# A change to a kernel

A Trainium2 kernel in Tile. Each change is traced through the code before it is run; then its result is given, and at the end why.

## The inputs

From the reference program:

~~~python
kernel_name = 'mk_rec_standalone_d1_rec_9f20fc'
def setup_inputs(seed: int = 0):
    np.random.seed(seed)
    _w = jnp.asarray
    def _rec_inputs():
        import jax
        import jax.numpy as jnp
        _rk = jax.random.key(seed)
        r_sparse_embedding = -9.29491e-06 + 0.100016 * jax.random.normal(jax.random.fold_in(_rk, 1), (1024, 39, 64), jnp.float32)
        return r_sparse_embedding
    r_sparse_embedding = _rec_inputs()
    def _L0_rec_setup():
        import jax, jax.numpy as jnp
        import numpy as np
        B, F, E = (2048, 39, 64)
        HID = [64, 64, 64]
        def _cin_layer(Xk, X0, W, b):
            O = W.shape[0]
            Hk, Fdim = (Xk.shape[1], X0.shape[1])
            Wr = W.reshape(O, Hk, Fdim)
            return jnp.einsum('bhe,bfe,ohf->boe', Xk, X0, Wr) + b[None, :, None]
        key = jax.random.key(seed)
        ks = jax.random.split(key, 10)
        x = jax.random.normal(ks[0], (B, F, E), dtype=jnp.float32) * 0.1
        in0, in12 = (F * F, F * HID[0])
        W0 = jax.random.normal(ks[1], (HID[0], in0), dtype=jnp.float32) * 0.02
        b0 = jnp.zeros((HID[0],), dtype=jnp.float32)
        W1 = jax.random.normal(ks[2], (HID[1], in12), dtype=jnp.float32) * 0.02
        b1 = jnp.zeros((HID[1],), dtype=jnp.float32)
        W2 = jax.random.normal(ks[3], (HID[2], in12), dtype=jnp.float32) * 0.02
        b2 = jnp.zeros((HID[2],), dtype=jnp.float32)
        fc_w = jax.random.normal(ks[4], (1, sum(HID)), dtype=jnp.float32) * 0.05
        fc_b = jnp.zeros((1,), dtype=jnp.float32)
        return {'sparse_embedding': x, 'W0': W0, 'b0': b0, 'W1': W1, 'b1': b1, 'W2': W2, 'b2': b2, 'fc_w': fc_w, 'fc_b': fc_b}
    _L0_rec_all = _L0_rec_setup()
    _L0_rec_in = {k: v for k, v in _L0_rec_all.items() if k in ('W0', 'b0', 'W1', 'b1', 'W2', 'b2', 'fc_w', 'fc_b', )}
    del _L0_rec_all
    return {
        "r_sparse_embedding": r_sparse_embedding,
        "L0_rec_W0": _L0_rec_in["W0"],
        "L0_rec_b0": _L0_rec_in["b0"],
        "L0_rec_W1": _L0_rec_in["W1"],
        "L0_rec_b1": _L0_rec_in["b1"],
        "L0_rec_W2": _L0_rec_in["W2"],
        "L0_rec_b2": _L0_rec_in["b2"],
        "L0_rec_fc_w": _L0_rec_in["fc_w"],
        "L0_rec_fc_b": _L0_rec_in["fc_b"],
    }
~~~

## The kernel

This version passes the check below.

~~~python
from contextlib import ExitStack
import concourse.bass as bass
import concourse.tile as tile
from concourse import mybir
from concourse._compat import with_exitstack
F32 = mybir.dt.float32
AF = mybir.ActivationFunctionType
ALU = mybir.AluOpType
AX = mybir.AxisListType
B, F, E, H = 1024, 39, 64, 64
FH = F * H
NG = 3
K = NG * F
STEP = (0, 15, 9, 6)
BASE = (0, 3, 5, 20)
LAST = 11
PAIRS = ((0, 1), (0, 2), (1, 2), (0, 3), (1, 3), (2, 3))
NCHUNK = len(PAIRS) + 1
MM = 512
SUB = 1024
BLK = 2048
BB = BLK // E
SB = SUB // E
NBLK = B // BB
FW = 2 * F
FX = FW + 2
_dist = sorted(
    min(d % F, -d % F)
    for i, k in PAIRS
    for j in range(NG)
    for d in [(STEP[k] - STEP[i]) * j + BASE[k] - BASE[i]]
)
assert sorted(_dist + [LAST]) == list(range(1, F // 2 + 1))
assert max(2 * s + b for s, b in zip(STEP, BASE)) < F
def rows(t, first, steps, n):
    base = t[:]
    width = base.ap[-1][1] if len(base.ap) == 2 else n
    ap = [[s * width, k] for s, k in steps] + [[1, n]]
    return bass.AP(base.tensor, base.offset + first * width, ap)
@with_exitstack
def cin_kernel(ctx: ExitStack, tc: tile.TileContext, x, w0t, b0, w1, b1, w2, b2, fc_w, fc_b, out):
    nc = tc.nc
    PSUM = bass.MemoryType.PSUM
    DRAM = bass.MemoryType.DRAM
    const = ctx.enter_context(tc.tile_pool(name="const", bufs=1))
    dram = ctx.enter_context(tc.tile_pool(name="dram", bufs=1, space=DRAM))
    xds = ctx.enter_context(tc.tile_pool(name="xds", bufs=4, space=DRAM))
    stage = ctx.enter_context(tc.tile_pool(name="stage", bufs=3))
    rolls = ctx.enter_context(tc.tile_pool(name="rolls", bufs=2))
    prods = ctx.enter_context(tc.tile_pool(name="prods", bufs=4))
    work = ctx.enter_context(tc.tile_pool(name="work", bufs=2))
    psum = ctx.enter_context(tc.tile_pool(name="psum", bufs=4, space=PSUM))
    ctx.enter_context(tc.manual_schedule())
    q = []
    for i in range(2):
        qt = const.tile([K, BLK], F32, name=f"q{i}")
        nc.gpsimd.memset(qt, 1.0)
        q.append(qt)
    xv = x.rearrange("b f e -> f b e")
    xs, xd, r = {}, {}, {}
    def load(n):
        xs[n] = stage.tile([F, BLK], F32, name="xs", tag="xs")
        nc.sync.dma_start(
            xs[n].rearrange("p (b e) -> p b e", e=E), xv[:, n * BB : (n + 1) * BB, :]
        )
    def store(n):
        xd[n] = xds.tile([FW, BLK], F32, name="xd", tag="xd")
        nc.sync.dma_start(xd[n][0:F], xs[n])
        nc.sync.dma_start(xd[n][F:FW], xs[n])
    def roll(n):
        r[n] = [rolls.tile([K, BLK], F32, name=f"r{i}", tag=f"r{i}") for i in range(4)]
        for i in range(4):
            nc.sync.dma_start(r[n][i], rows(xd[n], BASE[i], [(1, F), (STEP[i], NG)], BLK))
        qt = q[n % 2]
        nc.sync.dma_start(qt[0:K:NG], xd[n][LAST : LAST + F])
        nc.sync.dma_start(qt[1:K:NG], xd[n][0:F])
    w2s = const.tile([H, FH], F32, name="w2s")
    nc.sync.dma_start(w2s, w2)
    fc = const.tile([H, 3], F32, name="fc")
    nc.scalar.dma_start(fc, fc_w.rearrange("o (l h) -> h (o l)", h=H))
    w1s = const.tile([H, FH], F32, name="w1s")
    nc.scalar.dma_start(w1s, w1)
    wide0 = dram.tile([FW * FW, H], F32, name="wide0")
    wide0v = wide0.rearrange("(b a) h -> b (a h)", a=FW)
    w0v = w0t.rearrange("b a h -> b (a h)")
    for i in range(2):
        for k in range(2):
            nc.gpsimd.dma_start(
                wide0v[i * F : (i + 1) * F, k * F * H : (k + 1) * F * H], w0v
            )
    bias = const.tile([H, 2], F32, name="bias")
    nc.scalar.dma_start(bias[:, 0:1], b1.rearrange("(h o) -> h o", o=1))
    nc.scalar.dma_start(bias[:, 1:2], b2.rearrange("(h o) -> h o", o=1))
    b0s = const.tile([128, 1], F32, name="b0s")
    nc.scalar.dma_start(b0s[H:128], b0.rearrange("(h o) -> h o", o=1))
    fcb = const.tile([1, 1], F32, name="fcb")
    nc.scalar.dma_start(fcb, fc_b.rearrange("(p o) -> p o", o=1))
    load(0)
    store(0)
    load(1)
    roll(0)
    wa = const.tile([K, NCHUNK, 2 * H], F32, name="wa")
    wb = const.tile([K, NCHUNK, 2 * H], F32, name="wb")
    nc.vector.memset(wa[:, NCHUNK - 1, :], 0.0)
    nc.vector.memset(wb[:, NCHUNK - 1, :], 0.0)
    wfin = const.tile([H + F, 1], F32, name="wfin")
    nc.vector.memset(wfin[0:H], 1.0)
    fc2 = const.tile([H, 32], F32, name="fc2")
    nc.vector.tensor_copy(fc2, fc[:, 2:3].to_broadcast([H, 32]))
    v2 = const.tile([H, FX], F32, name="v2")
    nc.vector.tensor_copy(v2[:, FW:FX], fc[:, 1:2].to_broadcast([H, 2]))
    n8 = 8 * F
    pv = psum.tile([128, 2, MM], F32, name="pv", tag="po")
    for half in range(2):
        for t in range(4):
            g = 4 * half + t
            nc.tensor.matmul(
                pv[32 * t : 32 * t + 32, half, 0:n8],
                fc2,
                w2s[:, g * n8 : (g + 1) * n8],
                start=True,
                stop=True,
            )
    vrow = const.tile([128, 2, n8], F32, name="vrow")
    for half in range(2):
        nc.vector.tensor_copy(vrow[:, half], pv[:, half, 0:n8])
        nc.scalar.dma_start(v2[32 * half : 32 * half + 32, 0:F], vrow[0:128:32, half])
    nc.vector.tensor_copy(v2[:, F:FW], v2[:, 0:F])
    w1v = w1s.rearrange("o (h f) -> o f h", f=F)
    wide = dram.tile([FX * FW, H], F32, name="wide")
    widev = wide.rearrange("(b a) h -> b (a h)", a=FW)
    for g in range(5):
        f0, f1 = 8 * g, min(8 * g + 8, F)
        n = (f1 - f0) * H
        pt = psum.tile([128, SUB], F32, name="pt", tag="po")
        nc.tensor.matmul(pt[0:FX, :n], v2, w1v[:, f0:f1, :], start=True, stop=True)
        part = const.tile([FX, MM], F32, name=f"part{g}")
        nc.vector.tensor_copy(part[:, :n], pt[0:FX, :n])
        for k in range(2):
            nc.scalar.dma_start(widev[:, (k * F + f0) * H : (k * F + f1) * H], part[:, :n])
    def gather(engine, dst, table, i, k, cols):
        first = BASE[k] * FW + BASE[i]
        steps = [(FW + 1, F), (STEP[k] * FW + STEP[i], NG)]
        engine.dma_start(dst[:, cols], rows(table, first, steps, H))
    def line(engine, dst, table, j, cols, first, step):
        engine.dma_start(dst[j:K:NG, NCHUNK - 1, cols], rows(table, first, [(step, F)], H))
    tcol, wcol = slice(0, H), slice(H, 2 * H)
    for c, (i, k) in enumerate(PAIRS):
        gather(nc.gpsimd, wa[:, c], wide0, i, k, wcol)
        gather(nc.gpsimd, wb[:, c], wide0, k, i, wcol)
    line(nc.gpsimd, wa, wide0, 0, wcol, LAST * FW, FW + 1)
    line(nc.gpsimd, wb, wide0, 0, wcol, LAST, FW + 1)
    line(nc.gpsimd, wa, wide0, 1, wcol, 0, FW + 1)
    for c, (i, k) in enumerate(PAIRS):
        gather(nc.scalar, wa[:, c], wide, i, k, tcol)
        gather(nc.sync, wb[:, c], wide, k, i, tcol)
    line(nc.scalar, wa, wide, 0, tcol, LAST * FW, FW + 1)
    line(nc.sync, wb, wide, 0, tcol, LAST, FW + 1)
    line(nc.scalar, wa, wide, 1, tcol, 0, FW + 1)
    line(nc.sync, wa, wide, 2, tcol, FW * FW, 1)
    store(1)
    pc = psum.tile([128, SUB], F32, name="pc", tag="po")
    nc.tensor.matmul(pc[0:F, 0:1], v2[:, 0:F], bias[:, 0:1], start=True, stop=True)
    nc.tensor.matmul(pc[0:1, MM : MM + 1], bias[:, 0:1], fc[:, 1:2], start=True, stop=False)
    nc.tensor.matmul(pc[0:1, MM : MM + 1], bias[:, 1:2], fc[:, 2:3], start=False, stop=True)
    nc.scalar.copy(wfin[H : H + F], pc[0:F, 0:1])
    kfin = const.tile([1, 1], F32, name="kfin")
    nc.scalar.activation(kfin, pc[0:1, MM : MM + 1], AF.Identity, bias=fcb, scale=float(E))
    sums = const.tile([H + F, B], F32, name="sums")
    po, g = {}, {}
    def product(n, c):
        a, b = (r[n][PAIRS[c][0]], r[n][PAIRS[c][1]]) if c < len(PAIRS) else (r[n][0], q[n % 2])
        p = prods.tile([K, BLK], F32, name="p", tag="p")
        nc.vector.tensor_tensor(p, a, b, ALU.mult)
        return p
    def multiply(n, c, p):
        if c == 0:
            po[n] = [psum.tile([128, SUB], F32, name="po", tag="po") for _ in range(BLK // SUB)]
        for m in range(BLK // MM):
            nc.tensor.matmul(
                po[n][m // 2][:, bass.ts(m % 2, MM)],
                wa[:, c, :],
                p[:, bass.ts(m, MM)],
                start=(c == 0),
                stop=(c == NCHUNK - 1),
            )
    def fields(n):
        g[n] = []
        for h in range(BLK // SUB):
            gt = work.tile([H + F, SUB], F32, name="g", tag="g")
            nc.scalar.copy(gt[H : H + F], xs[n][:, bass.ts(h, SUB)])
            g[n].append(gt)
    def finish(n):
        x1 = []
        for h in range(BLK // SUB):
            t = work.tile([H, SUB], F32, name="x1", tag="x1")
            nc.scalar.activation(t, po[n][h][H:128, :], AF.Identity, bias=b0s[H:128])
            x1.append(t)
        for h in range(BLK // SUB):
            gt = g[n][h]
            nc.vector.scalar_tensor_tensor(
                gt[0:H], po[n][h][0:H, :], fc[:, 0:1], x1[h], ALU.add, ALU.mult
            )
            b_at = n * BB + h * SB
            nc.vector.tensor_reduce(
                sums[:, b_at : b_at + SB], gt.rearrange("p (b e) -> p b e", e=E), AX.X, ALU.add
            )
    for n in range(NBLK):
        if n + 1 < NBLK:
            roll(n + 1)
        if n + 2 < NBLK:
            load(n + 2)
            store(n + 2)
        for c in range(NCHUNK):
            p = product(n, c)
            if n == 0:
                nc.vector.tensor_tensor(wa[:, c], wa[:, c], wb[:, c], ALU.add)
            multiply(n, c, p)
            if n > 0 and c == 3:
                finish(n - 1)
        fields(n)
    finish(NBLK - 1)
    y = const.tile([1, B], F32, name="y")
    for m in range(B // MM):
        py = psum.tile([128, SUB], F32, name="py", tag="po")
        nc.tensor.matmul(py[0:1, 0:MM], wfin, sums[:, bass.ts(m, MM)], start=True, stop=True)
        nc.scalar.activation(y[:, bass.ts(m, MM)], py[0:1, 0:MM], AF.Identity, bias=kfin)
    nc.sync.dma_start(out.rearrange("b o -> o b"), y)
def kernel(
    r_sparse_embedding,
    L0_rec_W0,
    L0_rec_b0,
    L0_rec_W1,
    L0_rec_b1,
    L0_rec_W2,
    L0_rec_b2,
    L0_rec_fc_w,
    L0_rec_fc_b,
):
    import numpy as np
    import concourse.bacc as bacc
    from concourse.bass_utils import run_bass_kernel_spmd
    ins = {
        "x": r_sparse_embedding,
        "w0t": np.asarray(L0_rec_W0).reshape(H, F, F).transpose(2, 1, 0),
        "b0": L0_rec_b0,
        "w1": L0_rec_W1,
        "b1": L0_rec_b1,
        "w2": L0_rec_W2,
        "b2": L0_rec_b2,
        "fc_w": L0_rec_fc_w,
        "fc_b": L0_rec_fc_b,
    }
    nc = bacc.Bacc("TRN2", target_bir_lowering=False, num_devices=1)
    arrays, args = {}, []
    for name, a in ins.items():
        a = np.ascontiguousarray(a)
        arrays[f"in_{name}"] = a
        args.append(
            nc.dram_tensor(f"in_{name}", a.shape, mybir.dt.from_np(a.dtype), kind="ExternalInput").ap()
        )
    args.append(nc.dram_tensor("out_y", (B, 1), F32, kind="ExternalOutput").ap())
    with tile.TileContext(nc) as tc:
        cin_kernel(tc, *args)
    r = run_bass_kernel_spmd(nc, [arrays], core_ids=[0])
    return r.results[0]["out_y"]
~~~

## The check

Each version is built for the chip and then run in the instruction-level simulator with its race detector on. The run must end, and the outputs must be finite and agree with the reference within bounds. A version can fail by a data race, a semaphore race, a deadlock, NaN or inf, wrong values, a read of memory that it has not written, or a refusal by the build. The simulator fills memory that was never written with NaN and refuses most reads of bytes that still belong to an earlier tile. Tile gives a tile its slot at its first write; tiles of one tag take their slots in the order in which the code first writes them, while other ready work may be reordered; a deadlock over slots is found when the kernel is built.

## Change 1, to the kernel above

~~~diff
--- before.py
+++ after.py
@@ -44,23 +44,17 @@
     DRAM = bass.MemoryType.DRAM
     const = ctx.enter_context(tc.tile_pool(name="const", bufs=1))
     dram = ctx.enter_context(tc.tile_pool(name="dram", bufs=1, space=DRAM))
-    xds = ctx.enter_context(tc.tile_pool(name="xds", bufs=4, space=DRAM))
-    stage = ctx.enter_context(tc.tile_pool(name="stage", bufs=3))
+    xds = ctx.enter_context(tc.tile_pool(name="xds", bufs=5, space=DRAM))
+    stage = ctx.enter_context(tc.tile_pool(name="stage", bufs=4))
     rolls = ctx.enter_context(tc.tile_pool(name="rolls", bufs=2))
     prods = ctx.enter_context(tc.tile_pool(name="prods", bufs=4))
-    work = ctx.enter_context(tc.tile_pool(name="work", bufs=2))
     psum = ctx.enter_context(tc.tile_pool(name="psum", bufs=4, space=PSUM))
     ctx.enter_context(tc.manual_schedule())
-    q = []
-    for i in range(2):
-        qt = const.tile([K, BLK], F32, name=f"q{i}")
-        nc.gpsimd.memset(qt, 1.0)
-        q.append(qt)
     xv = x.rearrange("b f e -> f b e")
     xs, xd, r = {}, {}, {}
-    def load(n):
+    def load(n, engine):
         xs[n] = stage.tile([F, BLK], F32, name="xs", tag="xs")
-        nc.sync.dma_start(
+        engine.dma_start(
             xs[n].rearrange("p (b e) -> p b e", e=E), xv[:, n * BB : (n + 1) * BB, :]
         )
     def store(n):
@@ -74,98 +68,99 @@
         qt = q[n % 2]
         nc.sync.dma_start(qt[0:K:NG], xd[n][LAST : LAST + F])
         nc.sync.dma_start(qt[1:K:NG], xd[n][0:F])
-    w2s = const.tile([H, FH], F32, name="w2s")
-    nc.sync.dma_start(w2s, w2)
+    wa = const.tile([K, NCHUNK, 2 * H], F32, name="wa")
+    wb = const.tile([K, NCHUNK, 2 * H], F32, name="wb")
     fc = const.tile([H, 3], F32, name="fc")
-    nc.scalar.dma_start(fc, fc_w.rearrange("o (l h) -> h (o l)", h=H))
-    w1s = const.tile([H, FH], F32, name="w1s")
-    nc.scalar.dma_start(w1s, w1)
+    fc2 = const.tile([H, 32], F32, name="fc2")
+    v2 = const.tile([H, FX], F32, name="v2")
+    bias = const.tile([H, 2], F32, name="bias")
+    b0s = const.tile([128, 1], F32, name="b0s")
+    fcb = const.tile([1, 1], F32, name="fcb")
+    wfin = const.tile([H + F, 1], F32, name="wfin")
+    kfin = const.tile([1, 1], F32, name="kfin")
+    q = [const.tile([K, BLK], F32, name=f"q{i}") for i in range(2)]
     wide0 = dram.tile([FW * FW, H], F32, name="wide0")
     wide0v = wide0.rearrange("(b a) h -> b (a h)", a=FW)
-    w0v = w0t.rearrange("b a h -> b (a h)")
-    for i in range(2):
-        for k in range(2):
-            nc.gpsimd.dma_start(
-                wide0v[i * F : (i + 1) * F, k * F * H : (k + 1) * F * H], w0v
-            )
-    bias = const.tile([H, 2], F32, name="bias")
-    nc.scalar.dma_start(bias[:, 0:1], b1.rearrange("(h o) -> h o", o=1))
-    nc.scalar.dma_start(bias[:, 1:2], b2.rearrange("(h o) -> h o", o=1))
-    b0s = const.tile([128, 1], F32, name="b0s")
-    nc.scalar.dma_start(b0s[H:128], b0.rearrange("(h o) -> h o", o=1))
-    fcb = const.tile([1, 1], F32, name="fcb")
-    nc.scalar.dma_start(fcb, fc_b.rearrange("(p o) -> p o", o=1))
-    load(0)
-    store(0)
-    load(1)
-    roll(0)
-    wa = const.tile([K, NCHUNK, 2 * H], F32, name="wa")
-    wb = const.tile([K, NCHUNK, 2 * H], F32, name="wb")
-    nc.vector.memset(wa[:, NCHUNK - 1, :], 0.0)
-    nc.vector.memset(wb[:, NCHUNK - 1, :], 0.0)
-    wfin = const.tile([H + F, 1], F32, name="wfin")
-    nc.vector.memset(wfin[0:H], 1.0)
-    fc2 = const.tile([H, 32], F32, name="fc2")
-    nc.vector.tensor_copy(fc2, fc[:, 2:3].to_broadcast([H, 32]))
-    v2 = const.tile([H, FX], F32, name="v2")
-    nc.vector.tensor_copy(v2[:, FW:FX], fc[:, 1:2].to_broadcast([H, 2]))
-    n8 = 8 * F
-    pv = psum.tile([128, 2, MM], F32, name="pv", tag="po")
-    for half in range(2):
-        for t in range(4):
-            g = 4 * half + t
-            nc.tensor.matmul(
-                pv[32 * t : 32 * t + 32, half, 0:n8],
-                fc2,
-                w2s[:, g * n8 : (g + 1) * n8],
-                start=True,
-                stop=True,
-            )
-    vrow = const.tile([128, 2, n8], F32, name="vrow")
-    for half in range(2):
-        nc.vector.tensor_copy(vrow[:, half], pv[:, half, 0:n8])
-        nc.scalar.dma_start(v2[32 * half : 32 * half + 32, 0:F], vrow[0:128:32, half])
-    nc.vector.tensor_copy(v2[:, F:FW], v2[:, 0:F])
-    w1v = w1s.rearrange("o (h f) -> o f h", f=F)
     wide = dram.tile([FX * FW, H], F32, name="wide")
     widev = wide.rearrange("(b a) h -> b (a h)", a=FW)
-    for g in range(5):
-        f0, f1 = 8 * g, min(8 * g + 8, F)
-        n = (f1 - f0) * H
-        pt = psum.tile([128, SUB], F32, name="pt", tag="po")
-        nc.tensor.matmul(pt[0:FX, :n], v2, w1v[:, f0:f1, :], start=True, stop=True)
-        part = const.tile([FX, MM], F32, name=f"part{g}")
-        nc.vector.tensor_copy(part[:, :n], pt[0:FX, :n])
-        for k in range(2):
-            nc.scalar.dma_start(widev[:, (k * F + f0) * H : (k * F + f1) * H], part[:, :n])
+    prep = tc.tile_pool(name="prep", bufs=1)
+    with prep as prep:
+        w2s = prep.tile([H, FH], F32, name="w2s")
+        w1s = prep.tile([H, FH], F32, name="w1s")
+        nc.sync.dma_start(w2s, w2)
+        nc.scalar.dma_start(fc, fc_w.rearrange("o (l h) -> h (o l)", h=H))
+        nc.scalar.dma_start(w1s, w1)
+        load(0, nc.sync)
+        w0v = w0t.rearrange("b a h -> b (a h)")
+        for i in range(2):
+            for k in range(2):
+                engine = nc.scalar if i else nc.gpsimd
+                engine.dma_start(wide0v[i * F : (i + 1) * F, k * F * H : (k + 1) * F * H], w0v)
+        nc.scalar.dma_start(bias[:, 0:1], b1.rearrange("(h o) -> h o", o=1))
+        nc.scalar.dma_start(bias[:, 1:2], b2.rearrange("(h o) -> h o", o=1))
+        nc.scalar.dma_start(b0s[H:128], b0.rearrange("(h o) -> h o", o=1))
+        nc.scalar.dma_start(fcb, fc_b.rearrange("(p o) -> p o", o=1))
+        for qt in q:
+            nc.gpsimd.memset(qt, 1.0)
+        store(0)
+        roll(0)
+        nc.vector.memset(wa[:, NCHUNK - 1, :], 0.0)
+        nc.vector.memset(wb[:, NCHUNK - 1, :], 0.0)
+        nc.vector.memset(wfin[0:H], 1.0)
+        nc.vector.tensor_copy(fc2, fc[:, 2:3].to_broadcast([H, 32]))
+        nc.vector.tensor_copy(v2[:, FW:FX], fc[:, 1:2].to_broadcast([H, 2]))
+        n8 = 8 * F
+        pv = psum.tile([128, 2, MM], F32, name="pv", tag="po")
+        vrow = prep.tile([128, 2, n8], F32, name="vrow")
+        for half in range(2):
+            for t in range(4):
+                g = 4 * half + t
+                nc.tensor.matmul(
+                    pv[32 * t : 32 * t + 32, half, 0:n8],
+                    fc2,
+                    w2s[:, g * n8 : (g + 1) * n8],
+                    start=True,
+                    stop=True,
+                )
+            nc.vector.tensor_copy(vrow[:, half], pv[:, half, 0:n8])
+            nc.scalar.dma_start(v2[32 * half : 32 * half + 32, 0:F], vrow[0:128:32, half])
+        nc.vector.tensor_copy(v2[:, F:FW], v2[:, 0:F])
+        w1v = w1s.rearrange("o (h f) -> o f h", f=F)
+        for g in range(5):
+            f0, f1 = 8 * g, min(8 * g + 8, F)
+            n = (f1 - f0) * H
+            pt = psum.tile([128, SUB], F32, name="pt", tag="po")
+            nc.tensor.matmul(pt[0:FX, :n], v2, w1v[:, f0:f1, :], start=True, stop=True)
+            part = prep.tile([FX, MM], F32, name=f"part{g}")
+            nc.vector.tensor_copy(part[:, :n], pt[0:FX, :n])
+            for k in range(2):
+                nc.scalar.dma_start(widev[:, (k * F + f0) * H : (k * F + f1) * H], part[:, :n])
     def gather(engine, dst, table, i, k, cols):
         first = BASE[k] * FW + BASE[i]
         steps = [(FW + 1, F), (STEP[k] * FW + STEP[i], NG)]
         engine.dma_start(dst[:, cols], rows(table, first, steps, H))
     def line(engine, dst, table, j, cols, first, step):
         engine.dma_start(dst[j:K:NG, NCHUNK - 1, cols], rows(table, first, [(step, F)], H))
-    tcol, wcol = slice(0, H), slice(H, 2 * H)
-    for c, (i, k) in enumerate(PAIRS):
-        gather(nc.gpsimd, wa[:, c], wide0, i, k, wcol)
-        gather(nc.gpsimd, wb[:, c], wide0, k, i, wcol)
-    line(nc.gpsimd, wa, wide0, 0, wcol, LAST * FW, FW + 1)
-    line(nc.gpsimd, wb, wide0, 0, wcol, LAST, FW + 1)
-    line(nc.gpsimd, wa, wide0, 1, wcol, 0, FW + 1)
-    for c, (i, k) in enumerate(PAIRS):
-        gather(nc.scalar, wa[:, c], wide, i, k, tcol)
-        gather(nc.sync, wb[:, c], wide, k, i, tcol)
-    line(nc.scalar, wa, wide, 0, tcol, LAST * FW, FW + 1)
-    line(nc.sync, wb, wide, 0, tcol, LAST, FW + 1)
-    line(nc.scalar, wa, wide, 1, tcol, 0, FW + 1)
-    line(nc.sync, wa, wide, 2, tcol, FW * FW, 1)
+    def gathers(engine, other, table, cols):
+        for c, (i, k) in enumerate(PAIRS):
+            gather(engine, wa[:, c], table, i, k, cols)
+            gather(engine if c < 4 else other, wb[:, c], table, k, i, cols)
+        line(engine, wa, table, 0, cols, LAST * FW, FW + 1)
+        line(other, wb, table, 0, cols, LAST, FW + 1)
+        line(engine, wa, table, 1, cols, 0, FW + 1)
+    gathers(nc.gpsimd, nc.gpsimd, wide0, slice(H, 2 * H))
+    load(1, nc.gpsimd)
+    load(2, nc.gpsimd)
+    gathers(nc.scalar, nc.sync, wide, slice(0, H))
+    line(nc.sync, wa, wide, 2, slice(0, H), FW * FW, 1)
     store(1)
     pc = psum.tile([128, SUB], F32, name="pc", tag="po")
     nc.tensor.matmul(pc[0:F, 0:1], v2[:, 0:F], bias[:, 0:1], start=True, stop=True)
     nc.tensor.matmul(pc[0:1, MM : MM + 1], bias[:, 0:1], fc[:, 1:2], start=True, stop=False)
     nc.tensor.matmul(pc[0:1, MM : MM + 1], bias[:, 1:2], fc[:, 2:3], start=False, stop=True)
     nc.scalar.copy(wfin[H : H + F], pc[0:F, 0:1])
-    kfin = const.tile([1, 1], F32, name="kfin")
     nc.scalar.activation(kfin, pc[0:1, MM : MM + 1], AF.Identity, bias=fcb, scale=float(E))
+    work = ctx.enter_context(tc.tile_pool(name="work", bufs=2))
     sums = const.tile([H + F, B], F32, name="sums")
     po, g = {}, {}
     def product(n, c):
@@ -205,20 +200,26 @@
             nc.vector.tensor_reduce(
                 sums[:, b_at : b_at + SB], gt.rearrange("p (b e) -> p b e", e=E), AX.X, ALU.add
             )
-    for n in range(NBLK):
-        if n + 1 < NBLK:
-            roll(n + 1)
-        if n + 2 < NBLK:
-            load(n + 2)
-            store(n + 2)
-        for c in range(NCHUNK):
-            p = product(n, c)
-            if n == 0:
-                nc.vector.tensor_tensor(wa[:, c], wa[:, c], wb[:, c], ALU.add)
-            multiply(n, c, p)
-            if n > 0 and c == 3:
+    AHEAD = 4
+    steps = [(n, c) for n in range(NBLK) for c in range(NCHUNK)]
+    p = {s: product(*s) for s in steps[:AHEAD]}
+    for at, (n, c) in enumerate(steps):
+        if c == 0:
+            if n + 1 < NBLK:
+                roll(n + 1)
+            if n + 2 < NBLK:
+                store(n + 2)
+            if n + 3 < NBLK:
+                load(n + 3, nc.gpsimd)
+        if n == 0:
+            nc.vector.tensor_tensor(wa[:, c], wa[:, c], wb[:, c], ALU.add)
+        multiply(n, c, p.pop((n, c)))
+        if c == 0:
+            if n > 0:
                 finish(n - 1)
-        fields(n)
+            fields(n)
+        if at + AHEAD < len(steps):
+            p[steps[at + AHEAD]] = product(*steps[at + AHEAD])
     finish(NBLK - 1)
     y = const.tile([1, B], F32, name="y")
     for m in range(B // MM):
~~~

### Trace

1. Hunks in order.
 - Pools: `xds` 4→5, `stage` 3→4; `work` opens after the preparation instead of at the top.
 - `q` memsets move; `load` takes an engine.
 - Constants are declared early. `w2s`, `w1s`, `vrow` and `part0..4` go to a scoped pool `prep`.
 - Half of the `wide0` DMAs move to scalar; the `pv` copy joins the half loop.
 - The gathers become `gathers(engine, other, table, cols)`; `load(1)` and `load(2)` go to gpsimd.
 - The main loop makes products four steps ahead; `finish(n-1)` and `fields(n)` move to c == 0.

2. Space, bytes per partition. rolls: 4 tags x 2 x 8192 = 65536. prods: 4 x 8192 = 32768. stage: 4 x 8192 = 32768. q: 16384. wa and wb: 2 x 3584 = 7168. sums and y: 8192. The small constants come to under 1 KiB. Sum: about 163.5 KB. prep: 9984 + 9984 + 2496 + 5 x 2048 = 32704. work: 2 tags x 2 x 4096 = 16384. With prep live, about 196 KB. The Trainium skill's SBUF page leaves about 208 KiB = 212992 bytes. Even if work did not reuse prep's bytes: 162816 + 32704 + 16384 = 211904. The small constants are fc 12, fc2 128, v2 320, bias 8 and four of 4 bytes, 484 in all; padded to 32 bytes they are 32 + 128 + 320 + 32 + 4 x 32 = 640, giving 212544. It fits in either case.

3. Is any `prep` tile used after its scope? `w2s` is read by the `pv` matmuls, `w1v` by the `pt` matmuls, `vrow` by the v2 DMAs, `part` by the `widev` DMAs; all stand inside the `with`. After it, `pc` reads `v2`, `bias` and `fc`, all in `const`. Work's first write is `nc.scalar.copy(gt[H : H + F], ...)` at (0,0), later in program order than every prep reader, so a wait on the release of the reused bytes points backwards.

4. Who writes the constants before their first reads? `fc` DMA precedes the `fc2` and `v2` copies. v2 columns 78:80 come from the copy, 0:39 from two DMAs (four rows x 312 = 1248 = 32 x 39 values each), 39:78 from the last copy. All 80 are written before the first `pt` matmul. `wfin` 0:64 by memset, 64:103 by the scalar copy. `fcb` precedes `kfin`. Complete.

5. Is `q` memset before its rows are overwritten? `for qt in q: nc.gpsimd.memset(qt, 1.0)` precedes `roll(0)`, whose DMAs write rows 0::3 and 1::3 of q0; rows 2::3 stay 1.0. q1 is first overwritten in `roll(1)`. The overlapping writes are tracked as WAW.

6. Tables. `wide0` quadrants: i = 0 on gpsimd, i = 1 on scalar, k = 0 and 1 each; four quadrants, all written. The gpsimd gathers read scalar's rows too, a cross-queue RAW on a tracked tile. Per table, `gathers` emits six gathers into wa and six into wb, then wa line 0, wb line 0 and wa line 1. `line(nc.sync, wa, wide, 2, ...)` follows for tcol. Compared with the deleted list, the same 31 DMAs into the same columns remain. Chunk 6 of wa and wb is zeroed first, so wb rows 1::3 and 2::3 are finite. For chunks below 6 each gather fills 39 x 3 = 117 rows.

7. `pv` now has matmuls of half 1 after the vector copy of half 0. Half 0 is bytes 0..2047 and half 1 is 2048..4095, separate banks. A wait between them would still be backward. Each matmul writes 32 partitions at 32t with start and stop set; nothing accumulates.

8. Could the prods slots deadlock? Before the loop, products (0,0)..(0,3) fill the 4 slots. At at = 0, `multiply(0, 0, ...)` reads slot 0, then product (0,4) takes slot 0. At at = 3 multiply (0,3) precedes product (1,0). At at = 219 of 224, product index 223 = (31,6) is made; from 220 the guard stops. Every new first write follows the last reader of its slot. No forward wait.

9. Is `r[n+1]` ready for the lookahead? Product (n+1,0) is emitted at (n,3); `roll(n+1)` at (n,0). `roll(n+1)` reuses the slots of r[n-1], whose last reader is product (n-1,6), emitted at (n-1,2). q[(n+1)%2] has the same last reader. Product (n,6), emitted at (n,2), reads q[n%2], written by `roll(n)` at (n-1,0). For n = 31 there is no roll and no product of 32. Both directions hold.

10. Stage: 4 slots. At n, live blocks are n..n+2 and `load(n+3)` takes block n-1's slot. Readers of xs[n-1]: `store(n-1)` (emitted at n-3, or before the loop) and `fields(n-1)` at (n-1,0). Trip 0: load(3) takes the fourth slot. Trip 1: load(4) reuses xs[0], read by fields(0) at (0,0), earlier. Trip 28 loads 31; `store(31)` comes at 29 and `roll(31)` at 30. `store(n+2)` finds xs[n+2] loaded at n-1, and store(2) finds the new `load(2)`. store(0) and store(1) precede roll(0) and roll(1).

11. xd: `bufs=5`, in DRAM. xd[n-3] is last read by `roll(n-3)` at n-4, before `store(n+2)`. Closed.

12. PSUM: each tile is 4 KiB, two banks, four slots, eight banks. Preparation writes pv, pt x 5, pc; each is read before a later tile needs its slot. `multiply(n,0)` first writes po[n], reusing po[n-2], read by `finish(n-2)` at (n-1,0). `finish(n-1)` follows `multiply(n,0)`: po[n-1] and po[n] are then live, exactly four. At n = 0 the slots taken belong to pt tiles whose readers are already emitted. The last reader of po[31] is the final `finish`, before `py`.

13. g has 2 slots and fields now runs at c == 0. Does fields(n) overwrite g[n-1] too early? Within that branch `finish(n - 1)` stands first, reading both gt tiles, and `fields(n)` afterwards writes two. x1 also uses two per finish. The order is right, and final `finish(31)` uses g[31].

14. Weights in trip 0: the add of wa[:, c] and wb[:, c] precedes `multiply(0, c)`. Products ahead do not read wa. Each c is added once. Accumulation flags stay c == 0 and c == 6 in order, so the sums are unchanged.

15. Queues: gpsimd runs its w0 DMAs, memsets, gathers, loads; it needs only scalar's w0 DMAs. Sync needs load(0), the memsets, then wide. Scalar needs the v2 chain. All waits point to earlier code. Loads from gpsimd do not cast; 39 x 32 = 1248 runs of 256 B is a legal plain copy. The Trainium skill's DMA page says completion must come from the semaphore, not the queue, and the loads' reader on sync is a tracked cross-queue RAW.

16. Forecast: no fault was found. The riskiest new access is the write of g by `fields(n)` at c == 0 with two slots, closed by `finish(n - 1)` standing just above it; the second is the reuse of prep's bytes by work, closed by the release dependencies and by the byte total.

Verdict before the run: it passes the check (chance of passing: 88 in 100).

### Result

The version passed the check. It also gave the right result on a Trainium2 chip.

## Why change 1 passed

A near version deadlocked:

~~~text
DeadlockException: Deadlock detected!
Tile g_315 (needed by I-316, InstTensorCopy from kernel.py::186) is waiting for a slot of tag 'g' (without tag= or offset=, a tile's tag is its name) of pool 'work' (bufs=2); all of that tag's slots are held by g_245, g_247.
Tile xs_384 (needed by I-385, InstDMACopy from kernel.py::57) is waiting for a slot of tag 'xs' (without tag= or offset=, a tile's tag is its name) of pool 'stage' (bufs=4); all of that tag's slots are held by xs_189, xs_191, xs_243, xs_313.
[cut]
~~~

From that version to this one:

~~~diff
--- before.py
+++ after.py
@@ -101,8 +101,8 @@
         nc.scalar.dma_start(b0s[H:128], b0.rearrange("(h o) -> h o", o=1))
         nc.scalar.dma_start(fcb, fc_b.rearrange("(p o) -> p o", o=1))
+        for qt in q:
+            nc.gpsimd.memset(qt, 1.0)
         store(0)
         roll(0)
-        for qt in q:
-            nc.gpsimd.memset(qt, 1.0)
         nc.vector.memset(wa[:, NCHUNK - 1, :], 0.0)
         nc.vector.memset(wb[:, NCHUNK - 1, :], 0.0)
@@ -212,10 +212,11 @@
             if n + 3 < NBLK:
                 load(n + 3, nc.gpsimd)
-            fields(n)
         if n == 0:
             nc.vector.tensor_tensor(wa[:, c], wa[:, c], wb[:, c], ALU.add)
         multiply(n, c, p.pop((n, c)))
-        if c == 0 and n > 0:
-            finish(n - 1)
+        if c == 0:
+            if n > 0:
+                finish(n - 1)
+            fields(n)
         if at + AHEAD < len(steps):
             p[steps[at + AHEAD]] = product(*steps[at + AHEAD])
~~~

The place most easily broken is tag `g` of pool `work` (bufs=2). Each block first-writes two `g` tiles in `fields(n)`, and their last readers stand in `finish(n)`, which is written one trip later. The printed kernel writes `finish(n - 1)` first and `fields(n)` after it, so both slots are free by then.

The near version called `fields(n)` above the multiply and `finish(n - 1)` below it. At n = 1 the copy into the first tile of `g[1]` needed a slot. Both were held by the tiles of `g[0]`, whose readers in `finish(0)` came later in the code. The message says this: `g_315` waits while `g_245` and `g_247` hold the tag.

The `xs_384` line likely follows from it. That tile is likely block 5's, taken by `load(n + 3, nc.gpsimd)` at n = 2, with blocks 1 to 4 in the four slots. Block 1 cannot be freed before the stuck `fields(1)` has read it.

The deciding rule is that a tile takes its slot at its first write, in code order within its tag, and that under `manual_schedule()` an instruction that has to wait holds up everything written after it on its engine. The slot part comes from the stated rules of Tile, the engine order from the kernel's `manual_schedule()`, and both agree with the message. The diff also moves the `q` memsets above `roll(0)`. The message does not concern them: below `roll(0)` they would write 1.0 over the rows of `q[0]` that it loads, a fault of values and not of slots. The near version gave no program. This version passed the simulator and, separately, was right on the chip.

The trace in hindsight. The forecast was right. Step 13 decided it: two `g` slots, with `finish(n - 1)` above `fields(n)`. A step is false. Step 15 says of gpsimd that "it needs only scalar's w0 DMAs". Its `line` DMAs into chunk 6 also follow the vector memsets of `wa` and `wb`. From trip 1 its loads need a stage slot whose readers are `store(n-1)` on sync and `fields(n-1)` on scalar. Those readers stand earlier in the code, so the step's conclusion holds. The pass settles that the build found space, which step 2 put at 212544 bytes of about 208 KiB at worst.

To carry over. When software pipelining under `manual_schedule()` moves a tile's first write across the call that last reads the previous block's tiles of the same tag, check that with bufs equal to one block's tiles the last read is written before the new first write.
